# A change to a kernel

A Trainium2 kernel in Tile. Each change is traced through the code before it is run; then its result is given, and at the end why.

## The inputs

From the reference program:

~~~python
kernel_name = 'mk_conv_seq_d2_conv_nchw512_101b3e'
~~~

The reference program's inputs, by name, type and shape:

~~~text
x: float32 [8, 512, 32, 32]
L0_conv_gn_w: float32 [512]
L0_conv_gn_b: float32 [512]
L0_conv_qkv_w: float32 [1536, 512]
L0_conv_qkv_b: float32 [1536]
L0_conv_proj_w: float32 [512, 512]
L0_conv_proj_b: float32 [512]
L1_conv_wq: float32 [512, 512]
L1_conv_wk: float32 [512, 512]
L1_conv_wv: float32 [512, 512]
L1_conv_wo: float32 [512, 512]
L1_conv_ln_w: float32 [512]
L1_conv_ln_b: float32 [512]
~~~

## The kernel

This version passes the check below. Parts that the changes do not touch are left out, as marked.

~~~python
from contextlib import ExitStack
import concourse.bass as bass
# ... lines 3 to 14 stand in the diff
PSUM = bass.MemoryType.PSUM
DRAM = bass.MemoryType.DRAM
P = 128
B = 8
C = 512
N = 1024
CT = C // P
NB = N // P
NH = 2
HALF = N // NH
HEADS = 8
HD = 64
NPAIR = HEADS // 2
GROUP = 16
TOP = 256
RT = TOP // P
GN_EPS = 1e-5
LN_EPS = 1e-5
QK_SCALE = HD ** -0.5
SEL_SCALE = C ** -0.5
CLIP = 80.0
XT = 4
BLOCK = 32
# ... lines 38 to 87 stand in the diff
    for word in text.split():
        name = word.rstrip("+-")
        ahead = word.count("+") - word.count("-")
        kind = name.rstrip("0123456789")
        steps.append((kind, ahead, int(name[len(kind):] or 0)))
    return steps
@with_exitstack
# ... lines 95 to 106 left out
    wkT: bass.AP,
    wvT: bass.AP,
    woT: bass.AP,
    ln_w: bass.AP,
    ln_b: bass.AP,
    out: bass.AP,
):
# ... lines 114 to 120 stand in the diff
        t = const.tile([P, cols], F32, tag=name, name=name)
        nc.scalar.dma_start(t, src)
        return t
    def rsqrt(pool, ve, cols, name):
        y = pool.tile([P, cols], F32, tag="rs_y", name=f"rs_y_{name}")
        h = pool.tile([P, cols], I32, tag="rs_h", name=f"rs_h_{name}")
        nc.vector.tensor_scalar(h, ve.bitcast(I32), 1, None, ALU.logical_shift_right)
        nc.vector.tensor_scalar(y.bitcast(I32), h, -1, RSQRT_GUESS, ALU.mult, ALU.add)
        t = pool.tile([P, cols], F32, tag="rs_t", name=f"rs_t_{name}")
        for three in (3.0, 12.0, 768.0):
            nc.vector.tensor_mul(t, y, y)
            nc.vector.tensor_mul(t, t, ve)
            nc.vector.scalar_tensor_tensor(y, t, three, y, ALU.subtract, ALU.mult)
        return y, -1.0 / 8192.0
    xp = ctx.enter_context(tc.tile_pool(name="xp", bufs=1))
    wide = ctx.enter_context(tc.tile_pool(name="wide", bufs=1))
    keep_pool = ctx.enter_context(tc.tile_pool(name="r1", bufs=2))
    qp = ctx.enter_context(tc.tile_pool(name="qp", bufs=1))
    x_dram = [dram.tile([N, C], F32, tag=f"sx{b}", name=f"sx{b}") for b in range(B)]
# ... lines 140 to 166 stand in the diff
            if b % 2:
                x1[b] = [qk_tile(tag, i, f"x1_{b}_{tag}{i}") for tag in "qk" for i in range(2)]
# ... lines 169 to 179 stand in the diff
            w[name] = t[:, :, ts(i, C)]
        for c in range(CT):
            load_x1(0, c)
        for name, src in (("q", wqT), ("k", wkT)):
            nc.sync.dma_start(w[name], src.rearrange("(k p) o -> p k o", p=P))
    tiles, pools, x1, w = {}, {"r1": keep_pool}, {}, {}
    def qk_tile(tag, i, name):
        return qp.tile([P, N], F32, tag=f"{tag}{i}", name=name)
    def bank(key):
        if key not in tiles:
            tiles[key] = pools["g"].tile(
                [P, C], F32, tag="g", name="b_" + "_".join(map(str, key))
            )
        return tiles[key]
    def get(pool, key, shape, tag, bufs, dtype=F32):
        if key not in tiles:
# ... lines 196 to 209 stand in the diff
                tiles["R", b] = pools["up"].tile([P, NB, C], F32, tag=f"R{b % 3}", name=f"R_{b}")
            else:
                tiles["R", b] = xp.tile([P, CT, N], F32, tag="x0", name=f"R_{b}").rearrange(
# ... lines 213 to 290 stand in the diff
        nc.scalar.copy(get("r1", ("V", b, j), [P, C], "xT", XT), tiles["pv", b, j])
    def vput(b, j):
        nc.scalar.dma_start(rows_at(v_dram[b], j), tiles["V", b, j])
    def residual(b, j):
        r = rows(b)[:, j, :]
        nc.gpsimd.tensor_add(r, r, tiles["V", b, j])
    def place(b, _):
        cnt = tiles["count", b]
# ... lines 299 to 310 stand in the diff
            t = get("rp", ("pick", b, nb), [P, TOP], "pick", NB, BF16)
            nc.vector.tensor_scalar(
                t, iota_f, tiles["place", b][:, nb : nb + 1], None, ALU.is_equal
            )
    def holder(b, _):
        pn = bank(("pn", b))
# ... lines 317 to 328 stand in the diff
        def step(b, _):
            t = get(pool, (name, b), [P, RT, C], name, 2)
            for rb in range(RT):
                nc.gpsimd.indirect_dma_start(
                    t[:, rb, :], None, src[b][:, :],
                    bass.IndirectOffsetOnAxis(
                        ap=tiles["who", b][:, rb : rb + 1], axis=0
                    ),
                    bounds_check=N - 1, oob_is_err=False,
                )
        return step
    def selt(b, j):
        pt = bank(("st", b, j)).rearrange("p (a n) -> p a n", n=TOP)
# ... lines 342 to 344 left out
                    pt[:, a, ts(rb, P)], tiles["sel", b][:, rb, ts(2 * j + a, P)], ident
                )
    def selk(b, j):
# ... lines 348 to 350 left out
            tiles["st", b, j].rearrange("p (a n) -> p a n", n=TOP),
        )
    def qk(b, i):
        which, rb = divmod(i, RT)
# ... lines 355 to 360 left out
    def stats(b, i):
        which, rb = divmod(i, RT)
        bs = pools["mp"].tile([P, 6], F32, tag="bs", name=f"lbs_{b}_{i}", bufs=4)
# ... lines 364 to 371 left out
            get("mp", ("sd", b, which), [P, RT], "sd", 4), tiles["ve", b, which], AF.Sqrt
# ... lines 373 to 386 left out
        which, rb = divmod(i, RT)
# ... lines 388 to 395 left out
        pt = bank(("nt", b, i)).rearrange("p (a n) -> p a n", n=TOP)
# ... lines 397 to 400 left out
                    tiles["rows", b, which][:, rb, ts(2 * c2 + a, P)], ident,
# ... lines 402 to 404 left out
        pt = tiles["nt", b, i].rearrange("p (a n) -> p a n", n=TOP)
# ... lines 406 to 413 left out
        if ("sc", b) not in tiles:
            bank(("sc", b))
        psc = tiles["sc", b].rearrange("p (a n) -> p a n", n=TOP)
# ... lines 417 to 422 left out
        psc = tiles["sc", b].rearrange("p (a n) -> p a n", n=TOP)
        fin = pools["mp"].tile([P, RT, TOP], F32, tag="sfin", name=f"sfin_{b}", bufs=1)
# ... lines 425 to 432 left out
        s, den = tiles["s", b], get("mp", ("den", b), [P, RT], "den", 2)
        for rb in range(RT):
# ... lines 435 to 438 left out
    def inv(b, _):
        nc.vector.reciprocal(tiles["den", b], tiles["den", b])
    def probt(b, _):
        pt = bank(("ppt", b)).rearrange("p (a n) -> p a n", n=TOP)
# ... lines 443 to 447 left out
    def probk(b, _):
# ... lines 449 to 452 left out
    def att(b, rb):
# ... lines 454 to 459 left out
    def attk(b, rb):
# ... lines 461 to 463 left out
            tiles["sel", b][:, rb, :], ALU.mult, ALU.add,
        )
    def attput(b, _):
        nc.sync.dma_start(
            a_dram[b].rearrange("(r p) c -> p r c", p=P), tiles["att", b]
        )
    def fetch(b, j):
        nc.gpsimd.indirect_dma_start(
            rows(b)[:, j, :], None, a_dram[b][:, :],
            bass.IndirectOffsetOnAxis(ap=tiles["at", b][:, j : j + 1], axis=0),
            bounds_check=TOP - 1, oob_is_err=False,
# ... lines 475 to 484 stand in the diff
        h, g = divmod(i, 2)
        t = tiles["Y", b, i].rearrange("p (s n) -> p s n", n=P)
        d = out[b, ts(g, C // 2), ts(h, HALF)].rearrange("(s q) n -> q s n", q=BLOCK)
# ... lines 488 to 505 stand in the diff
        with ExitStack() as st:
            for name, bufs in (("tp", 4), ("rp", 2), ("up", 1), ("mp", 2)):
                pools[name] = st.enter_context(tc.tile_pool(name=f"{name}_1", bufs=bufs))
            pools["g"] = st.enter_context(tc.tile_pool(name="ps_g1", bufs=8, space=PSUM))
            order = in_order(BATCH)
            steps = [
                (name, t + ahead, i) for t in range(-2, B - 2) for name, ahead, i in order
                if 0 <= t + ahead and (t + ahead or name not in EARLY)
                and (t + ahead != 1 or name != "load")
# ... lines 515 to 519 left out
    def layer0():
        with ExitStack() as st:
            wpool = st.enter_context(tc.tile_pool(name="w0", bufs=1))
            vp = st.enter_context(tc.tile_pool(name="vp", bufs=2))
            op = st.enter_context(tc.tile_pool(name="op0", bufs=NPAIR + 2))
            ep = st.enter_context(tc.tile_pool(name="ep", bufs=14))
            mp = st.enter_context(tc.tile_pool(name="mp0", bufs=1))
            ap = st.enter_context(tc.tile_pool(name="ap", bufs=2))
            rp = st.enter_context(tc.tile_pool(name="rp0", bufs=2))
            sp = st.enter_context(tc.tile_pool(name="sp", bufs=2))
            ps_m = st.enter_context(tc.tile_pool(name="ps_m", bufs=1, space=PSUM))
            ps_s = st.enter_context(tc.tile_pool(name="ps_s", bufs=2, space=PSUM))
            ps_a = st.enter_context(tc.tile_pool(name="ps_a", bufs=1, space=PSUM))
            ps_g = st.enter_context(tc.tile_pool(name="ps_g", bufs=1, space=PSUM))
# ... lines 534 to 538 left out
            hs = {0: load_x(0)}
            gw = vector_of(gn_w, CT, "gw")
            gb = vector_of(gn_b, CT, "gb")
            wqkv = wide.tile([P, CT, 3 * C], F32, tag="w3", name="wqkv")
# ... lines 543 to 546 left out
            wp = wpool.tile([P, CT, C], F32, tag="wp", name="wp")
# ... lines 548 to 592 left out
            def norm_factors(b):
                gm, (rstd, factor) = gns[b][0], rsqrt(sp, groups.pop(b), CT, f"gn{b}")
                sc = sp.tile([P, CT], F32, tag="gsc", name=f"gsc_{b}")
# ... lines 596 to 600 left out
            def norm_apply(b, c):
                xt = hs[b]
                sc, sh = gns[b]
# ... lines 604 to 607 left out
            NORM = {
# ... lines 609 to 615 left out
            NORM1 = {
                (-1, "sub", 3): [(norm_stats, 0)], (-1, "take", 0): [(norm_stats, 1)],
                (-1, "inv", 0): [(norm_stats, 2)], (0, "max", 6): [(norm_stats, 3)],
            }
            def norms(t, name, j):
                for b in {t // (NPAIR * NH) + 1, (t + 4) // (NPAIR * NH) + 1}:
                    at = t - (b - 1) * NPAIR * NH
                    if 0 < b < B:
                        todo = NORM.get((at, name, j), []) if b > 1 or at >= 0 else []
                        if b == 1:
# ... lines 626 to 641 stand in the diff
                    nc.scalar.activation(
                        all_[p][:, ts(hf, HALF)], pq, AF.Identity, bias=bqkv[:, ot : ot + 1],
                    )
                return fill, empty
            def v_tokens(m, part):
                b, hm = divmod(m, NPAIR // 2)
# ... lines 648 to 657 stand in the diff
                        vs[m] = vp.tile([P, NB, 2 * P], F32, tag="v", name=f"v_{m}")
                    nc.scalar.copy(
                        vs[m][:, ts(part, 2), :], pv.rearrange("p (a c) -> p a c", c=2 * P)
                    )
                return fill, empty
# ... lines 663 to 678 stand in the diff
                    xr = rp.tile([P, HALF], F32, tag="xr", name=f"xr_{b}_{mt}_{hf}")
                nc.sync.dma_start(xr, x[b, ts(mt, P), ts(hf, HALF)])
                resid[b, mt, hf] = xr
            pb = wpool.tile([P, CT], F32, tag="pb", name="pb")
            def bias_row():
                def fill(pt):
                    for k in range(CT):
                        nc.tensor.matmul(
                            pt, bqkv[:, 2 * CT + k : 2 * CT + k + 1].broadcast_to([P, P]),
                            wp[:, k, :], start=(k == 0), stop=(k == CT - 1),
                        )
                def empty(pt):
                    resid["row"] = rp.tile([P, C], F32, tag="xr", name="bias_row")
                    nc.scalar.copy(resid["row"], pt)
                return fill, empty
            def bias_columns():
                def fill(pt):
# ... lines 696 to 698 left out
                def empty(pt):
# ... lines 700 to 703 left out
            def side(t):
                todo = []
                p, hf = divmod(t, NH)
                b, at = divmod(t, NPAIR * NH)
                m, part = divmod(t, 2 * NH)
                if hf == 0 and p + 1 < PAIRS:
                    todo += [project(p + 1, 1, h) for h in (1, 0)]
                if hf == 1 and p + 2 < PAIRS:
                    todo += [project(p + 2, 0, h) for h in (1, 0)]
                if m + 1 < PAIRS // 2:
                    todo.append(v_tokens(m + 1, part))
# ... lines 715 to 721 stand in the diff
                    todo.append((bias_row, bias_columns)[t - 2]())
# ... lines 723 to 735 stand in the diff
                def fill(pt):
                    for c in range(CT):
                        nc.tensor.transpose(pt[:, ts(c, P)], pair[:, c, ts(mt, P)], ident)
                def empty(pt):
                    if "wvn" not in tiles:
# ... lines 741 to 750 stand in the diff
                def fill(pt):
                    for mt in range(CT):
                        nc.tensor.matmul(
                            pt, tiles["wvn"][:, mt, ts(c, P)], tiles["pair"][:, mt, C:],
                            start=(mt == 0), stop=(mt == CT - 1),
                        )
                def empty(pt):
                    nc.scalar.copy(w["vo"][:, c, :], pt)
# ... lines 759 to 769 stand in the diff
                def fill(pv):
                    tiles["pv", 0, j] = pv
                    vo(0, j)
                def empty(pv):
                    vkeep(0, j)
                    vput(0, j)
                    residual(0, j)
                return fill, empty
            sides, banks = {}, {}
            def fill(t, i):
# ... lines 780 to 784 left out
            def empty(t, i):
                if (t, i) in banks:
                    sides[t][i][1](banks.pop((t, i)))
            def scores(t, j):
                p, hf = divmod(t, NH)
                sc = ps_s.tile([P, 2, HALF], F32, tag="s", name=f"sc_{t}_{j}")
# ... lines 791 to 798 left out
            def keep(t, j):
# ... lines 800 to 806 left out
            def turn(t, _):
                m = high.pop(t)
                r = sp.tile([P, BLOCKS], F32, tag="quarter", name=f"quarter_{t}")
                for hh in range(2):
                    th = keep_pool.tile([P, C], F32, tag="xT", name=f"mT_{t}_{hh}", bufs=XT)
                    nc.vector.transpose(th, m[:, hh, :])
                    nc.vector.tensor_reduce(
                        r[:, ts(hh, BLOCKS // 2)], th.rearrange("p (s k) -> p s k", k=BLOCK),
                        AX.X, ALU.max,
                    )
# ... lines 817 to 823 stand in the diff
                nc.vector.tensor_reduce(
                    neg, four.rearrange("s a q -> s q a"), AX.X, ALU.max, negate=True
                )
                d = dram.tile([2, BLOCKS // 2, BLOCK], F32, tag="neg", name=f"negd_{t}", bufs=4)
                nc.sync.dma_start(d.rearrange("h s q -> (h s) q"), neg)
                high[t] = []
                for hh in range(2):
                    nb = keep_pool.tile([P, C], F32, tag="xT", name=f"nb_{t}_{hh}", bufs=XT)
                    flat = d[hh].rearrange("s q -> (s q)").unsqueeze(0)
                    nc.sync.dma_start(nb, flat.to_broadcast([P, HALF]))
                    high[t].append(nb)
            def spread(t, _):
# ... lines 836 to 843 left out
            def add(t, j):
# ... lines 845 to 847 left out
            def values(t, j):
                p, hf = divmod(t, NH)
# ... lines 850 to 858 left out
            def total(t, _):
                den = ps_s.tile([P, 2, HALF], F32, tag="s", name=f"den_{t}")
# ... lines 861 to 885 left out
            def divide(t, _):
                p, hf = divmod(t, NH)
                if hf == 0:
                    os[p] = op.tile([P, N], F32, tag="o", name=f"o_{p}")
# ... lines 890 to 902 left out
            def also(step):
                if count_of[0] in (4, 7, 10, 13, 16):
                    pt = ps_g.tile([P, HALF], F32, tag="g", name=f"last_{count_of[0]}")
                else:
                    pt = ps_s.tile([P, 2, HALF], F32, tag="s", name=f"last_{count_of[0]}")[:, 0, :]
                step[0](pt)
                flush()
                last.append((step[1], pt))
                count_of[0] += 1
            def flush():
                while last:
                    end, pt = last.pop()
# ... lines 915 to 924 stand in the diff
                    hs[b + 2] = load_x(b + 2)
                if b == B - 1 and at == 0:
                    pair = tiles["pair"] = xp.tile([P, CT, N], F32, tag="x0", name="pair")
                    for i, src in enumerate((wvT, woT)):
                        nc.sync.dma_start(
                            pair[:, :, ts(i, C)], src.rearrange("(k p) o -> p k o", p=P)
# ... lines 931 to 933 left out
                if 0 < b < B and at < CT:
                    load_residual(b - 1, at, 0)
                if 0 < b < B and 1 <= at <= CT:
                    load_residual(b - 1, at - 1, 1)
                if t == UNITS - 1:
                    for mt in range(3):
                        load_residual(B - 1, mt, 0, spare(f"xr_last_{mt}")[:, :HALF])
                    for c in range(CT):
                        load_x1(1, c)
            outs = [(CT - 1, 0)] + [(mt, 1) for mt in range(CT)]
            def begin_layer1():
# ... lines 945 to 963 stand in the diff
                for i, one in enumerate(outs):
# ... lines 965 to 977 stand in the diff
                mean_sum(0, ps_g.tile([P, HALF], F32, tag="g", name="pm_0"))
                mean_take(0)
                spread_of(0)
                variance_sum(0, ps_g.tile([P, HALF], F32, tag="g", name="pv_0"))
                variance_take(0)
                norm_factors(0)
                for c in range(CT):
                    norm_apply(0, c)
# ... lines 986 to 995 stand in the diff
                    if step == "empty":
                        end, pt = pending.pop(0)
                        end(pt)
                    else:
                        pool, tag = ((ps_g, "g"), (ps_a, "av"))[len(firsts) % 2]
                        firsts.append(step)
                        pt = pool.tile([P, HALF], F32, tag=tag, name=f"first_{len(firsts)}")
                        step[0](pt)
                        pending.append((step[1], pt))
# ... lines 1005 to 1009 left out
                for t in range(-max(ahead for _, ahead, _ in order), UNITS + 1):
# ... lines 1011 to 1014 left out
                    for name, ahead, j in order:
                        late = name in ("den", "take", "inv", "div") and t + ahead == UNITS - 1
                        if 0 <= t + ahead < UNITS and not late:
                            STEPS[name](t + ahead, j)
                        for step in FIRST_STEPS.get((t, name, j), []):
                            first(step)
                        norms(t, name, j)
# ... lines 1022 to 1028 stand in the diff
    layer0()
    layer1()
def kernel(**inputs):
    import numpy as _np
    import concourse.bacc as _bacc
    import concourse.tile as _tile
    from concourse import mybir as _mybir
    from concourse.bass_utils import run_bass_kernel_spmd as _run
# ... lines 1037 to 1069 left out
~~~

## The check

Each version is built for the chip and then run in the instruction-level simulator with its race detector on. The run must end, and the outputs must be finite and agree with the reference within bounds. A version can fail by a data race, a semaphore race, a deadlock, NaN or inf, wrong values, a read of memory that it has not written, or a refusal by the build. The simulator fills memory that was never written with NaN and refuses most reads of bytes that still belong to an earlier tile. Tile gives a tile its slot at its first write; tiles of one tag take their slots in the order in which the code first writes them, while other ready work may be reordered; a deadlock over slots is found when the kernel is built.

## Change 1, to the kernel above

~~~diff
--- before.py
+++ after.py
@@ -3,12 +3,11 @@
 import concourse.tile as tile
 from concourse import mybir
 from concourse.bass import ts
-from concourse.masks import make_identity, make_lower_triangular
+from concourse.masks import make_identity
 from concourse._compat import with_exitstack
 F32 = mybir.dt.float32
 BF16 = mybir.dt.bfloat16
 I32 = mybir.dt.int32
-U32 = mybir.dt.uint32
 AF = mybir.ActivationFunctionType
 ALU = mybir.AluOpType
 AX = mybir.AxisListType
@@ -38,50 +37,50 @@
 BLOCKS = 2 * HALF // BLOCK
 Q = P // BLOCK
 J = HALF // P
-PIECES = 4
 ET = mybir.EngineType
 ORDERED = {ET.PE, ET.DVE, ET.Activation, ET.Pool, ET.SP}
 F32_MAX = 3.4028234663852886e38
 RSQRT_GUESS = 0x5F3759DF
 SLOT = """
-fill1 max5+ sc3+ spread empty1 max2+ sub1 exp1 sub0 sub2 sc6+ fill0 exp0 keep3+ div- val1 sub5
-add1 max3+ val0 exp2 max6+ exp5 val2 sub6 add2 empty0 keep6+ sub3 val5 sub7 exp6 fill3+ add5
-sc4+ exp3 sub4 empty3+ add6 exp7 sc7+ max4+ exp4 keep4+ add3 max7+ fill2+ keep7+ turn+ neg+
-sc0++ add7 sc1++ val3 keep0++ val6 val4 val7 keep1++ add4 den max1++ empty2+ fill4 take inv
-sc5++ sc2++ keep5++ empty4 keep2++
+fill1 max5+ keep2+ max2+ spread val3- val4- sc7+ empty1 sub0 sub1 exp0 sub5 exp1 sc6+ exp5
+sub4 fill0 div- val5 exp4 add1 add4 max6+ sub2 keep7+ max7+ empty0 sub7 sub6 exp2 val0 keep6+
+exp7 sub3 val1 fill3+ empty3+ sc3+ sc4+ add5 fill4 add2 val2 exp6 max3+ val7 keep3+ max4+ add6
+turn+ add7 keep4+ neg+ val6 exp3 sc0++ empty4 add3 keep0++ sc1++ fill2 max1++ den keep1++ take
+empty2 inv sc5++ sc2++ keep5++
 """
 BATCH = """
-load2++ vkeep4 count0 place scale3- pick1 vkeep3 resid5 scale1- normt0- load0++ vo1+ scale0-
-vkeep1+ score0- vkeep6+ resid4 pick0 score1- holder vo0+ vput3 load3++ square5+ who getx vo2+
-square7+ square6+ square4+ clip- rget0+ exp- probt- load1++ selt1 probk- vput4 inv- selt0
-att1- att0- turn2++ selk1 selk0 square0+ resid3 store0-- store1-- square2+ atget- attk1-
-square1+ square3+ vkeep0+ attk0- finite+ turn3++ qk2 qk3 turn0++ resid6+ stats2 nput+ vkeep2+
-stats3 resid1+ vput0+ var1 qk0 root1 qk1 attput- nget+ rput2++ turn1++ factor1 vo7+ fetch7-
-vput1+ stats0 fetch4- norm2 count7+ fetch5- vput6+ norm3 vkeep7+ rput3++ vo3+ fetch6- count2+
-atput stats1 var0 rput0++ root0 vo5+ fetch1- fetch0- normt2 rput1++ vkeep5+ vput5+ count4+
-normt3 factor0 fetch3- fetch2- count1+ resid2+ vput2+ back2- back3- store2- back0- scale2
-vput7+ count3+ store3- vo4+ back1- rget1++ norm0 getv norm1 count5+ resid7+ normt1 count6+
-vo6++ resid0+
+load0 load1 load2 load3 row0 square0 keep0 row1 square1 keep1 row2 square2 keep2 row3 square3
+keep3 row4 square4 keep4 row5 square5 keep5 row6 square6 keep6 row7 square7 keep7 put0 put1
+finite nput nget vo0 vkeep0 vput0 resid0 count0 vo1 vkeep1 vput1 resid1 count1 vo2 vkeep2
+vput2 resid2 count2 vo3 vkeep3 vput3 resid3 count3 vo4 vkeep4 vput4 resid4 count4 vo5 vkeep5
+vput5 resid5 count5 vo6 vkeep6 vput6 resid6 count6 vo7 vkeep7 vput7 resid7 count7 place pick0
+pick1 holder who getx getv selt0 selk0 selt1 selk1 qk0 qk1 stats0 stats1 qk2 qk3 stats2 stats3
+var0 var1 root0 root1 factor0 factor1 norm0 norm1 norm2 norm3 normt0 normt1 normt2 normt3
+scale0 scale1 scale2 scale3 score0 score1 clip exp inv probt probk att0 attk0 att1 attk1
+attput fetch0 fetch1 fetch2 fetch3 fetch4 fetch5 fetch6 fetch7 back0 store0 back1 store1 back2
+store2 back3 store3
 """
 END = """
-normt0-- vkeep3- vkeep4- rget0 resid5- scale1-- count0- scale0-- place- vput4- atput- scale3--
-pick0- atget-- vo2 vkeep6 square4 square3 square2 resid3- square6 score0-- atget- vput6
-square7 square0 square5 score1-- pick1- holder- square1 store0--- who- vo3 vput3- clip--
-finite vo7 nput resid4- vo1 vo0 getx- vkeep2 selt0- nget exp-- probt-- resid6 inv-- count5
-count6 vkeep3 probk-- resid3 resid2 vput2 count1 count4 selt1- vkeep0 vo4 count3 vput0 count0
-count7 att0-- vkeep1 vkeep7 att1-- count2 selk1- place selk0- pick0 vput3 pick1 qk3- qk2- qk1-
-holder getv- attk1-- vkeep4 resid0 qk0- attk0-- store1--- who stats2- vput1 vo5 stats3- var1-
-stats1- atput getx root1- attput-- stats0- var0- fetch1-- factor1- root0- selt0 fetch2--
-norm2- norm3- factor0- fetch3-- norm1- selt1 norm0- selk0 fetch0-- atget selk1 normt3- normt2-
-normt0- scale2- vkeep5 scale0- vput7 scale3- vput5 back1-- normt1- scale1- qk3 vput4 fetch4--
-qk2 stats3 score0- score1- qk1 fetch5-- stats2 var1 back0-- clip- root1 stats1 factor1
-fetch6-- exp- norm2 norm3 qk0 stats0 getv probt- fetch7-- resid1 var0 probk- normt3 root0 inv-
-factor0 scale3 att1- back2-- normt2 norm1 norm0 att0- scale2 resid4 normt0 attk0- attk1-
-normt1 scale0 scale1 attput- store1-- back3-- fetch4- store0-- score1 resid5 fetch3- score0
-fetch6- clip exp probt probk fetch2- store2-- store3-- fetch0- fetch5- inv att1 att0 attk1
-fetch7- attk0 resid7 fetch1- back2- attput fetch3 back0- back1- back3- fetch1 fetch0 store2-
-fetch2 store1- store0- fetch5 fetch6 fetch4 store3- fetch7 back1 back0 store1 back2 store0
-back3 store2 store3
+load0- load1- load2- load3- row0- square0- keep0- row1- square1- keep1- row2- square2- keep2-
+row3- square3- keep3- row4- square4- keep4- row5- square5- keep5- row6- square6- keep6- row7-
+square7- keep7- put0- put1- finite- nput- nget- vo0- vkeep0- vput0- resid0- count0- vo1-
+vkeep1- vput1- resid1- count1- vo2- vkeep2- vput2- resid2- count2- vo3- vkeep3- vput3- resid3-
+count3- vo4- vkeep4- vput4- resid4- count4- vo5- vkeep5- vput5- resid5- count5- vo6- vkeep6-
+vput6- resid6- count6- vo7- vkeep7- vput7- resid7- count7- place- pick0- pick1- holder- who-
+getx- getv- selt0- selk0- selt1- selk1- qk0- qk1- stats0- stats1- qk2- qk3- stats2- stats3-
+var0- var1- root0- root1- factor0- factor1- norm0- norm1- norm2- norm3- normt0- normt1-
+normt2- normt3- scale0- scale1- scale2- scale3- score0- score1- clip- exp- inv- probt- probk-
+att0- attk0- att1- attk1- attput- fetch0- fetch1- fetch2- fetch3- fetch4- fetch5- fetch6-
+fetch7- back0- store0- back1- store1- back2- store2- back3- store3- load0 load1 load2 load3
+row0 square0 keep0 row1 square1 keep1 row2 square2 keep2 row3 square3 keep3 row4 square4 keep4
+row5 square5 keep5 row6 square6 keep6 row7 square7 keep7 put0 put1 finite nput nget vo0 vkeep0
+vput0 resid0 count0 vo1 vkeep1 vput1 resid1 count1 vo2 vkeep2 vput2 resid2 count2 vo3 vkeep3
+vput3 resid3 count3 vo4 vkeep4 vput4 resid4 count4 vo5 vkeep5 vput5 resid5 count5 vo6 vkeep6
+vput6 resid6 count6 vo7 vkeep7 vput7 resid7 count7 place pick0 pick1 holder who getx getv
+selt0 selk0 selt1 selk1 qk0 qk1 stats0 stats1 qk2 qk3 stats2 stats3 var0 var1 root0 root1
+factor0 factor1 norm0 norm1 norm2 norm3 normt0 normt1 normt2 normt3 scale0 scale1 scale2
+scale3 score0 score1 clip exp inv probt probk att0 attk0 att1 attk1 attput fetch0 fetch1
+fetch2 fetch3 fetch4 fetch5 fetch6 fetch7 back0 store0 back1 store1 back2 store2 back3 store3
 """
 def in_order(text):
     steps = []
@@ -114,7 +113,7 @@
     nc = tc.nc
     const = ctx.enter_context(tc.tile_pool(name="const", bufs=1))
     dram = ctx.enter_context(tc.tile_pool(name="dram", bufs=1, space=DRAM))
-    x1_dram = [dram.tile([C, N], F32, tag=f"x1d{b}", name=f"x1d{b}") for b in range(B)]
+    x1_dram = [dram.tile([P, CT, N], F32, tag=f"x1d{b}", name=f"x1d{b}") for b in range(B)]
     ident = const.tile([P, P], F32, tag="ident", name="ident")
     make_identity(nc, ident)
     def vector_of(src, cols, name):
@@ -140,27 +139,28 @@
     v_dram = [dram.tile([N, C], F32, tag=f"sv{b}", name=f"sv{b}") for b in range(B)]
     a_dram = [dram.tile([TOP, C], F32, tag=f"sa{b}", name=f"sa{b}") for b in range(B)]
     n_dram = [dram.tile([N], F32, tag=f"sn{b}", name=f"sn{b}") for b in range(B)]
-    at_dram = [dram.tile([N], U32, tag=f"st{b}", name=f"st{b}") for b in range(B)]
-    before = const.tile([P, P], F32, tag="before", name="before")
+    before = const.tile([P, HALF + J], BF16, tag="before", name="before")
     iota_f = const.tile([P, TOP], F32, tag="iota_f", name="iota_f")
-    token = const.tile([P, NB, 2], BF16, tag="token", name="token")
+    token = const.tile([P, NB, 3], BF16, tag="token", name="token")
     def constants():
         w["ln_w"] = vector_of(ln_w, CT, "lw")
         w["ln_b"] = vector_of(ln_b, CT, "lb")
-        make_lower_triangular(nc, before, val=1.0, diag=False)
+        nc.gpsimd.memset(before, 1.0)
+        nc.gpsimd.affine_select(
+            out=before, in_=before, compare_op=ALU.is_ge, fill=0.0, base=J - 1,
+            pattern=[[-1, HALF + J]], channel_multiplier=J,
+        )
         nc.gpsimd.iota(
             iota_f, pattern=[[1, TOP]], base=0, channel_multiplier=0,
             allow_small_or_imprecise_dtypes=True,
         )
-        part = const.tile([P, 2, NB], F32, tag="part", name="part")
-        nc.gpsimd.iota(
-            part[:, 0, :], pattern=[[0, NB]], base=0, channel_multiplier=1,
-            allow_small_or_imprecise_dtypes=True,
-        )
-        nc.gpsimd.iota(
-            part[:, 1, :], pattern=[[P, NB]], base=0, channel_multiplier=0,
-            allow_small_or_imprecise_dtypes=True,
-        )
+        part = const.tile([P, 3, NB], F32, tag="part", name="part")
+        for i, (h_step, j_step, p_step) in enumerate(((0, 0, J), (0, 1, 0), (HALF, 0, 0))):
+            nc.gpsimd.iota(
+                part[:, i, :].rearrange("p (h j) -> p h j", h=NH),
+                pattern=[[h_step, NH], [j_step, J]], base=0, channel_multiplier=p_step,
+                allow_small_or_imprecise_dtypes=True,
+            )
         nc.vector.tensor_copy(token, part.rearrange("p k a -> p a k"))
     def load_x1(b, c):
         if b not in x1:
@@ -169,11 +169,7 @@
             else:
                 t = xp.tile([P, CT, N], F32, tag="x1", name=f"x1_{b}")
                 x1[b] = [t[:, i, :] for i in range(CT)]
-        for a in range(Q):
-            nc.sync.dma_start(
-                x1[b][c][ts(a, BLOCK), :],
-                x1_dram[b][a * P + c * BLOCK : a * P + (c + 1) * BLOCK, :],
-            )
+        nc.sync.dma_start(x1[b][c], x1_dram[b][:, c, :])
     def load_layer1():
         t = wide.tile([P, CT, 3 * C], F32, tag="w3", name="w1")
         for i, (name, src) in enumerate((("q", wqT), ("k", wkT), ("vo", None))):
@@ -196,14 +192,12 @@
             name = "_".join(map(str, key))
             tiles[key] = pools[pool].tile(shape, dtype, tag=tag, name=name, bufs=bufs)
         return tiles[key]
-    def tokens_of(t, j):
-        return t.rearrange("c (h p j) -> c h j p", h=NH, j=J)[:, j // J, j % J, :]
+    def row(b, j):
+        pt = bank(("pt", b, j))
+        for c in range(CT):
+            nc.tensor.transpose(pt[:, ts(c, P)], x1[b][c][:, ts(j, P)], ident)
     def rows_at(d, j):
         return d.rearrange("(h p j) c -> h j p c", h=NH, j=J)[j // J, j % J]
-    def by_tile(t, c):
-        return t.rearrange("p (a m q) -> p m a q", a=Q, m=CT)[:, c]
-    def place_of(d):
-        return d.rearrange("(h p j) -> p h j", h=NH, j=J)
     def rows(b):
         if ("R", b) not in tiles:
             if b % 3:
@@ -213,78 +207,61 @@
                     "p c (a n) -> p (c a) n", n=C
                 )
         return tiles["R", b]
-    def piece(key):
-        t = pools["tp"].tile([P, N], F32, tag="T", name="_".join(map(str, key)))
-        tiles[key] = t
-        return t
-    def turn(b, u):
-        t = piece(("T", b, u)).rearrange("p (s c q) -> p c s q", c=CT, q=BLOCK)
-        for c in range(CT):
-            nc.vector.transpose(
-                t[:, c], x1[b][c][:, ts(u, N // 4)].rearrange("p (s r) -> p s r", r=BLOCK)
-            )
-    def rput(b, u):
-        t = tiles["T", b, u].rearrange("p (s n) -> p s n", n=P)
-        d = x_dram[b][ts(u, N // 4), :].rearrange("(s r) c -> r s c", r=BLOCK)
-        for a in range(Q):
-            nc.sync.dma_start(d[:, :, ts(a, P)], t[ts(a, BLOCK)])
-    def rget(b, h):
-        nc.sync.dma_start(
-            rows(b)[:, ts(h, J), :],
-            x_dram[b][ts(h, HALF), :].rearrange("(p j) c -> p j c", j=J),
-        )
-    def square(b, j, src=None):
+    def square(b, j):
         norm = get("r1", ("norm", b), [P, NB], "norm", 2)
         sq = keep_pool.tile([P, C], F32, tag="sq", name=f"sq_{b}_{j}", bufs=1)
-        nc.scalar.activation(
-            sq, rows(b)[:, j, :] if src is None else src, AF.Square,
-            accum_out=norm[:, j : j + 1],
+        nc.scalar.activation(sq, tiles["pt", b, j], AF.Square, accum_out=norm[:, j : j + 1])
+    def keep_row(b, j):
+        nc.scalar.copy(rows(b)[:, j, :], tiles["pt", b, j])
+    def put(b, h):
+        nc.sync.dma_start(
+            x_dram[b][ts(h, HALF), :].rearrange("(p j) c -> p j c", j=J),
+            rows(b)[:, ts(h, J), :],
         )
     def finite(b, _):
         norm = tiles["norm", b]
         fin = keep_pool.tile([P, NB], F32, tag="fin", name=f"fin_{b}")
         nc.vector.tensor_scalar(fin, norm, 0.0, F32_MAX, ALU.max, ALU.min)
-        nc.vector.scalar_tensor_tensor(fin, norm, F32_MAX, fin, ALU.is_le, ALU.mult)
-        tiles["fin", b] = fin
+        col = get("r1", ("col", b), [P, NB], "col", 2)
+        nc.vector.scalar_tensor_tensor(col, norm, F32_MAX, fin, ALU.is_le, ALU.mult)
     def nput(b, _):
         nc.sync.dma_start(
-            place_of(n_dram[b]), tiles["fin", b].rearrange("p (h j) -> p h j", h=NH)
+            n_dram[b].rearrange("(h p j) -> p h j", h=NH, j=J),
+            tiles["col", b].rearrange("p (h j) -> p h j", h=NH),
         )
     def nget(b, _):
         nc.sync.dma_start(
             get("rp", ("imp", b), [P, N], "imp", 1), n_dram[b].unsqueeze(0).to_broadcast([P, N])
         )
-        nc.sync.dma_start(
-            get("r1", ("col", b), [P, NB], "col", 2), n_dram[b].rearrange("(a p) -> p a", p=P)
-        )
-    def count(b, j):
+    def count(b, i):
         cnt = get("r1", ("count", b), [P, 3, NB], "count", 2)
         imps = tiles["imp", b]
-        mine = tiles["col", b][:, j : j + 1]
-        lo, hi = j * P, (j + 1) * P
+        mine = tiles["col", b][:, i : i + 1]
+        h, j = divmod(i, J)
+        own = slice(h * HALF, h * HALF + HALF)
         junk = tiles.get("junk")
         if junk is None:
-            junk = pools["rp"].tile([P, N], F32, tag="junk", name=f"junk_{b}_{j}", bufs=1)
-        if lo:
+            junk = pools["rp"].tile([P, N], F32, tag="junk", name=f"junk_{b}_{i}", bufs=1)
+        if h:
             nc.vector.tensor_scalar(
-                junk[:, :lo], imps[:, :lo], mine, None, ALU.is_ge, ALU.add,
-                accum_out=cnt[:, 0, j : j + 1],
+                junk[:, :HALF], imps[:, :HALF], mine, None, ALU.is_ge, ALU.add,
+                accum_out=cnt[:, 0, i : i + 1],
             )
         else:
-            nc.vector.memset(cnt[:, 0, 0:1], 0.0)
+            nc.vector.memset(cnt[:, 0, i : i + 1], 0.0)
         nc.vector.tensor_scalar(
-            junk[:, lo:], imps[:, lo:], mine, None, ALU.is_gt, ALU.add,
-            accum_out=cnt[:, 1, j : j + 1],
+            junk[:, h * HALF :], imps[:, h * HALF :], mine, None, ALU.is_gt, ALU.add,
+            accum_out=cnt[:, 1, i : i + 1],
         )
         nc.vector.scalar_tensor_tensor(
-            junk[:, lo:hi], imps[:, lo:hi], mine, before, ALU.is_equal, ALU.mult,
-            accum_out=cnt[:, 2, j : j + 1],
+            junk[:, own], imps[:, own], mine, before[:, J - j : J - j + HALF],
+            ALU.is_equal, ALU.mult, accum_out=cnt[:, 2, i : i + 1],
         )
     def vo(b, j):
         pv = bank(("pv", b, j))
         for k in range(CT):
             nc.tensor.matmul(
-                pv, tokens_of(x1[b][k], j), w["vo"][:, k, :],
+                pv, x1[b][k][:, ts(j, P)], w["vo"][:, k, :],
                 start=(k == 0), stop=(k == CT - 1),
             )
     def vkeep(b, j):
@@ -299,12 +276,7 @@
         t = get("rp", ("place", b), [P, NB], "place", 2)
         nc.vector.tensor_add(t, cnt[:, 0, :], cnt[:, 1, :])
         nc.vector.tensor_add(t, t, cnt[:, 2, :])
-        nc.vector.tensor_copy(get("rp", ("to", b), [P, NB], "to", 2, U32), t)
-    def atput(b, _):
-        nc.sync.dma_start(at_dram[b].rearrange("(a p) -> p a", p=P), tiles["to", b])
-    def atget(b, _):
-        t = get("rp", ("at", b), [P, NB], "at", 4, U32)
-        nc.sync.dma_start(t.rearrange("p (h j) -> p h j", h=NH), place_of(at_dram[b]))
+        nc.vector.tensor_copy(get("rp", ("at", b), [P, NB], "at", 4, mybir.dt.uint32), t)
     def pick(b, j):
         for i in range(NB // 2):
             nb = j * (NB // 2) + i
@@ -317,12 +289,12 @@
         for rb in range(RT):
             for nb in range(NB):
                 nc.tensor.matmul(
-                    pn[:, ts(rb, 2)], tiles["pick", b, nb][:, ts(rb, P)], token[:, nb, :],
+                    pn[:, ts(rb, 3)], tiles["pick", b, nb][:, ts(rb, P)], token[:, nb, :],
                     start=(nb == 0), stop=(nb == NB - 1),
                 )
     def who(b, _):
         f = pools["rp"].tile([P, RT], F32, tag="who", name=f"who_{b}")
-        pn = tiles["pn", b][:, : 2 * RT].rearrange("p (r k) -> p r k", k=2)
+        pn = tiles["pn", b][:, : 3 * RT].rearrange("p (r k) -> p r k", k=3)
         nc.vector.tensor_reduce(f, pn, AX.X, ALU.add)
         nc.vector.tensor_copy(get("rp", ("who", b), [P, RT], "holder", 2, mybir.dt.uint32), f)
     def gather(name, pool, src):
@@ -475,10 +447,11 @@
         )
     def back(b, i):
         h, g = divmod(i, 2)
-        t = piece(("Y", b, i)).rearrange("p (s k j) -> p j s k", k=BLOCK, j=J)
+        t = pools["tp"].tile([P, N], F32, tag="T", name=f"Y_{b}_{i}")
+        tiles["Y", b, i] = t
         for j in range(J):
             nc.vector.transpose(
-                t[:, j],
+                t.rearrange("p (s k j) -> p j s k", k=BLOCK, j=J)[:, j],
                 rows(b)[:, h * J + j, ts(g, C // 2)].rearrange("p (s q) -> p s q", q=BLOCK),
             )
     def store(b, i):
@@ -488,18 +461,17 @@
         for a in range(Q):
             nc.sync.dma_start(d[:, :, ts(a, P)], t[ts(a, BLOCK)])
     STEPS1 = {
-        "turn": turn, "rput": rput, "rget": rget, "square": square, "finite": finite,
-        "nput": nput, "nget": nget, "count": count, "vo": vo, "vkeep": vkeep, "vput": vput,
-        "resid": residual, "place": place, "atput": atput, "atget": atget, "pick": pick,
-        "holder": holder, "who": who, "getx": gather("sel", "mp", x_dram),
-        "getv": gather("vs", "mp", v_dram), "selt": selt,
-        "selk": selk, "qk": qk, "stats": stats, "var": var, "root": root, "factor": factor, "norm": normal,
-        "normt": normt, "scale": scale, "score": score, "clip": clip, "exp": exp, "inv": inv,
-        "probt": probt, "probk": probk, "att": att, "attk": attk, "attput": attput,
-        "fetch": fetch, "back": back, "store": store, "load": load_x1,
+        "load": load_x1, "row": row, "square": square, "keep": keep_row, "put": put,
+        "finite": finite, "nput": nput, "nget": nget, "count": count, "vo": vo, "vkeep": vkeep,
+        "vput": vput, "resid": residual, "place": place, "pick": pick, "holder": holder,
+        "who": who, "getx": gather("sel", "mp", x_dram), "getv": gather("vs", "mp", v_dram),
+        "selt": selt, "selk": selk, "qk": qk, "stats": stats, "var": var, "root": root,
+        "factor": factor, "norm": normal, "normt": normt, "scale": scale, "score": score,
+        "clip": clip, "exp": exp, "inv": inv, "probt": probt, "probk": probk, "att": att,
+        "attk": attk, "attput": attput, "fetch": fetch, "back": back, "store": store,
     }
     EARLY = {
-        "load", "turn", "rput", "rget", "square", "finite", "nput", "nget", "count", "vo",
+        "load", "row", "square", "keep", "put", "finite", "nput", "nget", "count", "vo",
         "vkeep", "vput", "resid",
     }
     def layer1():
@@ -626,16 +598,18 @@
                             todo = todo + NORM1.get((at, name, j), [])
                         for step, *which in todo:
                             step(b, *which)
+            def product(out, wide_, moving, k):
+                for r in (slice(0, HD), slice(HD, P)):
+                    nc.tensor.matmul(
+                        out[r, :], wide_[:, r], moving, start=(k == 0), stop=(k == CT - 1),
+                    )
             def project(p, which, hf):
                 b, hp = divmod(p, NPAIR)
                 all_ = (qs, ks)[which]
                 ot = which * CT + hp
                 def fill(pq):
                     for k in range(CT):
-                        nc.tensor.matmul(
-                            pq, wqkv[:, k, ts(ot, P)], hs[b][:, k, ts(hf, HALF)],
-                            start=(k == 0), stop=(k == CT - 1),
-                        )
+                        product(pq, wqkv[:, k, ts(ot, P)], hs[b][:, k, ts(hf, HALF)], k)
                 def empty(pq):
                     if p not in all_:
                         all_[p] = qk_tile("qk"[which], p % 2, f"{'qk'[which]}_{p}")
@@ -648,10 +622,9 @@
                 def fill(pv):
                     for j in range(2):
                         for k in range(CT):
-                            nc.tensor.matmul(
+                            product(
                                 pv[:, ts(j, 2 * P)], hs[b][:, k, ts(2 * part + j, P)],
-                                wqkv[:, k, 2 * C + hm * 2 * P : 2 * C + (hm + 1) * 2 * P],
-                                start=(k == 0), stop=(k == CT - 1),
+                                wqkv[:, k, 2 * C + hm * 2 * P : 2 * C + (hm + 1) * 2 * P], k,
                             )
                 def empty(pv):
                     if part == 0:
@@ -663,16 +636,19 @@
             def project_out(b, mt, hf):
                 def fill(po):
                     for k in range(CT):
-                        nc.tensor.matmul(
-                            po, wp[:, k, ts(mt, P)], os[b * NPAIR + k][:, ts(hf, HALF)],
-                            start=(k == 0), stop=(k == CT - 1),
-                        )
+                        product(po, wp[:, k, ts(mt, P)], os[b * NPAIR + k][:, ts(hf, HALF)], k)
                 def empty(po):
                     xr = resid.pop((b, mt, hf))
+                    if b < B - 1:
+                        t = keep_pool.tile([P, C], F32, tag="sq", name=f"xo_{b}_{mt}_{hf}", bufs=1)
+                    else:
+                        t = spare(f"xo_{mt}_{hf}")[:, :HALF]
                     nc.vector.scalar_tensor_tensor(
-                        xr, po, pb[:, mt : mt + 1], xr, ALU.add, ALU.add,
+                        t.rearrange("c (j p) -> c j p", j=J), po.rearrange("c (p j) -> c j p", j=J),
+                        pb[:, mt : mt + 1], xr.rearrange("c (p j) -> c j p", j=J),
+                        ALU.add, ALU.add,
                     )
-                    nc.sync.dma_start(x1_dram[b][ts(mt, P), ts(hf, HALF)], xr)
+                    nc.sync.dma_start(x1_dram[b][:, mt, ts(hf, HALF)], t)
                 return fill, empty
             def load_residual(b, mt, hf, xr=None):
                 if xr is None:
@@ -715,7 +691,7 @@
                 if b and 1 <= at <= CT:
                     todo += [project_out(b - 1, at - 1, h) for h in range(NH)]
                 if t == 0:
-                    todo[2:] = [v_tokens(0, 1), project(1, 0, 0), project(1, 0, 1)]
+                    todo[2:] = [project(1, 0, 1), project(1, 0, 0)]
                 if t == 1:
                     todo.append(v_tokens(1, 0))
                 if 2 <= t <= 3:
@@ -723,13 +699,13 @@
                 if t == UNITS - 4:
                     todo.insert(2, turned_values(0))
                 if t == UNITS - 3:
-                    todo = [joint(0), turned_values(3), turned_values(2), turned_values(1), joint(3)]
+                    todo = [turned_values(3), turned_values(2), joint(2), turned_values(1), joint(1)]
                 if t == UNITS - 2:
-                    todo = [token_rows(1), token_rows(0), joint(2), joint(1), token_rows(2)]
+                    todo = [token_rows(0), joint(3), token_values(0), joint(0), token_rows(2)]
                 if t == UNITS - 1:
                     todo = [
-                        token_values(2), token_rows(3), token_values(1), token_values(0),
-                        project_out(B - 1, 0, 0),
+                        token_values(2), token_values(1), project_out(B - 1, 0, 0),
+                        token_rows(1), token_values(3),
                     ]
                 return todo
             def turned_values(mt):
@@ -741,10 +717,7 @@
                         tiles["wvn"] = vp.tile([P, NB, 2 * P], F32, tag="v", name="wvn").rearrange(
                             "p (m a) c -> p m (a c)", m=CT
                         )
-                    nc.scalar.copy(
-                        tiles["wvn"][:, mt, :].rearrange("p (m a q) -> p m a q", a=Q, m=CT),
-                        pt.rearrange("p (a m q) -> p m a q", a=Q, m=CT),
-                    )
+                    nc.scalar.copy(tiles["wvn"][:, mt, :], pt)
                 pair = tiles["pair"]
                 return fill, empty
             def joint(c):
@@ -759,11 +732,11 @@
                 return fill, empty
             def token_rows(j):
                 def fill(pt):
-                    for c in range(CT):
-                        nc.tensor.transpose(by_tile(pt, c), tokens_of(x1[0][c], j), ident)
+                    tiles["pt", 0, j] = pt
+                    row(0, j)
                 def empty(pt):
-                    square(0, j, pt)
-                    nc.scalar.copy(rows(0)[:, j, :], pt)
+                    square(0, j)
+                    keep_row(0, j)
                     nc.scalar.dma_start(rows_at(x_dram[0], j), rows(0)[:, j, :])
                 return fill, empty
             def token_values(j):
@@ -817,7 +790,7 @@
                 high[t] = r
             def negate(t, _):
                 r = high.pop(t)
-                four = sp.tile([BLOCKS, P // BLOCK, BLOCK], F32, tag="four", name=f"four_{t}")
+                four = sp.tile([BLOCKS, P // BLOCK, BLOCK], F32, tag="four", name=f"four_{t}", bufs=1)
                 for a in range(P // BLOCK):
                     nc.vector.transpose(four[:, a, :], r[ts(a, BLOCK), :])
                 neg = sp.tile([BLOCKS, BLOCK], F32, tag="neg", name=f"neg_{t}")
@@ -915,10 +888,6 @@
                     end(pt)
             def spare(name):
                 return ep.tile([P, 2, HALF], F32, tag="e", name=name).rearrange("p a n -> p (a n)")
-            def count_first(j):
-                tiles["junk"] = spare(f"junk_{j}")
-                count(0, j)
-                del tiles["junk"]
             def loads(t):
                 b, at = divmod(t, NPAIR * NH)
                 if 0 <= t and at == CT and b + 2 < B:
@@ -945,19 +914,20 @@
                 for one in outs[:2]:
                     load_residual(B - 1, *one)
                 for one in (
-                    project_out(B - 1, 1, 0), project_out(B - 1, 2, 0), token_rows(5),
-                    token_rows(6), token_values(3),
+                    project_out(B - 1, 1, 0), project_out(B - 1, 2, 0), token_rows(4),
+                    token_rows(5), token_values(4),
                 ):
                     also(one)
                 total(UNITS - 1, 0)
                 take(UNITS - 1, 0)
                 invert(UNITS - 1, 0)
-                for one in (token_rows(7), token_values(4), token_values(5)):
+                for one in (token_rows(6), token_rows(7), token_values(5)):
                     also(one)
                 finite(0, 0)
                 nput(0, 0)
                 tiles["imp", 0] = spare("imp_0")
                 nget(0, 0)
+                tiles["junk"] = spare("junk_0")
                 also(token_values(6))
                 flush()
             def finish():
@@ -965,13 +935,14 @@
                     if 0 < i < len(outs) - 1:
                         load_residual(B - 1, *outs[i + 1], spare(f"xr_last_{3 + i}")[:, :HALF])
                     also(project_out(B - 1, *one))
-                    count_first(i)
+                    count(0, i)
                     if i == 0:
                         also(token_values(7))
                         divide(UNITS - 1, 0)
                 flush()
-                for j in range(len(outs), NB):
-                    count_first(j)
+                for i in range(len(outs), NB):
+                    count(0, i)
+                del tiles["junk"]
             with tc.manual_schedule(engines=ORDERED):
                 for c in range(CT):
                     norm_stats(0, c)
@@ -986,10 +957,11 @@
                 FIRST_STEPS = {
                     (-2, "sc", 1): [v_tokens(0, 0)],
                     (-2, "sc", 2): ["empty", project(0, 0, 1)],
-                    (-1, "sc", 6): ["empty", v_tokens(0, 2)],
-                    (-1, "sc", 7): ["empty"],
-                    (-1, "empty", 2): [v_tokens(0, 3)],
-                    (-1, "keep", 2): ["empty"],
+                    (-1, "sc", 7): ["empty", v_tokens(0, 2)],
+                    (-1, "sc", 6): ["empty", v_tokens(0, 1)],
+                    (-1, "keep", 7): ["empty"],
+                    (-1, "sc", 4): [v_tokens(0, 3)],
+                    (-1, "turn", 0): ["empty"],
                 }
                 pending = []
                 def first(step):
@@ -1022,7 +994,7 @@
                         if name == "div":
                             loads(t)
                         if t == UNITS - 1 and (name, j) == ("fill", 1):
-                            also(token_rows(4))
+                            also(token_rows(3))
                     if t == UNITS - 1:
                         begin_layer1()
                 finish()
~~~

### Trace

1. Hunks in order.
   - Imports: `make_lower_triangular` and `U32` go.
   - `SLOT`: reordered, with `val3- val4-`. `BATCH` and `END` become plain sequences.
   - `x1_dram`: `[P, CT, N]`. `at_dram` is dropped.
   - Constants: `before` is BF16 `[P, 516]`; `token` and `part` get three parts.
   - `load_x1`: one DMA.
   - `row`/`square`/`keep_row`/`put` replace `turn`/`rput`/`rget`.
   - `col` is written in `finite`; `count` works by halves; `at` comes straight from `place`; `holder`/`who` use 3 columns.
   - `product` splits matmuls into 64-row outputs.
   - `project_out` writes a permuted tile in `sq` or `spare`.
   - `side`: new lists for t=0 and UNITS-3..UNITS-1. `four` gets bufs=1. The lists in `begin_layer1`, `finish`, `FIRST_STEPS` and the `also` call change.

2. Token order. The output view `c (j p)` takes `po` as `c (p j)`, so column j*128+p of a half holds token 4p+j. `row` transposes `ts(j, P)`, and `rows_at` addresses `(h p j)`, the same token. `put` writes `(p j) c` from `rows(b)[:, ts(h, J), :]`, which matches. Channels are natural in `x1`, `pt` and `wvn`, so `vo` contracts matching rows.

3. Does `before` give the tie rule? It is 1 where 3 + 4p - x >= 0. The slice starts at J-j, so x = y+4-j and the condition is y <= 4p+j-1, strictly earlier tokens. For h=1 the first half uses `is_ge` and the rest `is_gt`; for h=0 count 0 is zeroed. That is correct.

4. `token` parts are 4p (at most 508), j, and 512h, all exact in BF16. `pn[:, ts(rb, 3)]` and the reduction with k=3 agree. Each `rb` group ends before the next one starts, so clearing the bank's bits harms nothing.

5. `product`: both halves use start at k=0 in the same bank. The Trainium skill's PSUM page says a first matmul clears only the quadrants it writes; rows 0-63 are quadrants 0-1 and rows 64-127 are quadrants 2-3, so neither half loses bits. An output start at partition 64 is one of the allowed column positions. In `v_tokens`, j=1 clears bits of j=0 only after j=0's sum is complete.

6. `FIRST_STEPS`. At t=-2: sc1 fills v(0,0), then sc2 empties it and fills project(0,0,1). At t=-1 the order is sc7, sc6, keep7, sc4, turn: empty and v(0,2); empty and v(0,1); empty; v(0,3); empty. Pools alternate av, g, av, g, av. `fill3+` at t=-1 uses g after v(0,1) was emptied at keep7. No slot is held across.

7. Early side steps. For t=0 the list is [project(1,1,1), project(1,1,0), project(1,0,1), project(1,0,0)]; index 3 is filled at iteration -1 and index 2 at 0. `sc0++` for unit 2 comes after indices 0, 1 and 3 are emptied. For t=1, v_tokens(1,0) is index 3 and runs an iteration ahead of part 1 at index 2, so `vs[1]` exists.

8. The `ep` ring. If each `keep` holds one of the 14 `e` slots until its `val` and `add` (bodies left out), the peak is after `keep2+`: two of unit t-1, eight of t, four of t+1, which is 14. `val3- val4-` come before `keep7+`. It fits. The start flags of `values` are in left-out lines.

9. Layer-1 weights at the tail. With fill order 3 (one iteration ahead), 1, 0, 4, 2: tv1 and tv0 run in iteration 60, tv2, tv3, joint0, joint1 and joint2 in iteration 61 after the needed copies, and joint3 first in iteration 62. `R_0` takes the `x0` slot of `pair` at `empty0` of iteration 62, after joint3's fill, so there is no cycle.

10. Now each token's row must be written before its `residual`. Lists: UNITS-2 = `token_rows(0), joint(3), token_values(0), joint(0), token_rows(2)`; UNITS-1 = `token_values(2), token_values(1), project_out(B - 1, 0, 0), token_rows(1), token_values(3)`.
    - j=0: row at index 0, value at index 2 of iteration 62. Good.
    - j=1: row at index 3, an iteration ahead (62); value in 63. Good.
    - j=2: row at index 4 in 62; value in 63. Good.
    - j=3: value at index 4 of UNITS-1, so `fill4` and `empty4` in iteration 63. Where is row 3? `if t == UNITS - 1 and (name, j) == ("fill", 1): also(token_rows(3))`.

11. When does row 3 get written? `also` runs `step[0](pt)`, then `flush()`, and only afterwards `last.append((step[1], pt))`. Its own empty is therefore deferred to the next `also` or `flush`. In the printed code the next such call is the first `also(one)` in `begin_layer1`, called after the SLOT loop of iteration 63. `keep_row(0, 3)`, the only writer of `rows(0)[:, 3, :]` before that residual, is issued there.

12. What does `empty4` of iteration 63 do? `empty(pv)` calls `vkeep(0, 3)`, `vput(0, 3)`, `residual(0, 3)`. The last runs `nc.gpsimd.tensor_add(r, r, tiles["V", b, j])` with r = `rows(0)[:, 3, :]`. In code order it precedes the write, so no dependency on that write can exist; the later copy waits for the add instead. Pool is in `ORDERED`, under the manual schedule.

13. Does anything else fill those bytes? `R_0` is the `xp` tile of tag `x0`, whose slot last held `pair`; rows 0, 1 and 2 are written by then, index 3 is not. The passing version paired `also(token_rows(4))` with `token_values(4)` in `begin_layer1`, after the flush. A hidden flush could sit in the left-out body of `fill` or the left-out lines of the loop; none is printed.

14. Remaining: rows 4 to 7 are emptied before values 4 to 7 in `begin_layer1` and `finish`; `finite` follows `token_rows(7)`, emptied by `also(token_values(5))`. `junk` and `imp` come from `spare` and are set before `count`. In layer 1 the plain sequences meet every producer before its reader, and batch 0's `EARLY` steps are skipped.

15. Weighing: the constants, layout and matmul split close. The one fault met on every schedule is the in-place add on row tile 3 of batch 0 before its first write, reading bytes of `R_0` never written under that tile and last owned by `pair`. The simulator should refuse this read before wrong values could reach an output. Left-out lines are the only doubt.

Verdict before the run: it reads memory that it has not written, or goes out of bounds (chance of passing: 6 in 100).

### Result

The version read memory that it had not written, or went out of bounds.

~~~text
RuntimeError: Attempt to read data for sbuf tensor R_0_11974 (id: 1566) accessed memory that's potentially conflicting with
  - pair_10866 (line 896, id: 1421)
~~~

## Trying a fix

Steps 10 to 13 found this fault: the read of `R_0` is the add of `residual(0, 3)`, and `pair` still owns those bytes. A repair must empty `token_rows(3)` before `token_values(3)`; exchanging their two places does so without another PSUM tile.

~~~diff
--- before.py
+++ after.py
@@ -706,5 +706,5 @@
                     todo = [
                         token_values(2), token_values(1), project_out(B - 1, 0, 0),
-                        token_rows(1), token_values(3),
+                        token_rows(1), token_rows(3),
                     ]
                 return todo
@@ -995,5 +995,5 @@
                             loads(t)
                         if t == UNITS - 1 and (name, j) == ("fill", 1):
-                            also(token_rows(3))
+                            also(token_values(3))
                     if t == UNITS - 1:
                         begin_layer1()
~~~

Row 3 is now written at `empty4` of the last iteration, and the deferred empty of `token_values(3)` runs at the first `also` in `begin_layer1`, after that write. `w["vo"]` is complete an iteration earlier, and the number of `also` calls stays the same. The `xT` tile of value 3 moves later, still ahead of value 4. The remaining risk is a later fault hidden by this one, in the new layer-1 order or in left-out lines. Chance of passing: 79 in 100.

The patched version passed the check.

The run confirms that exchanging the two places removes the refused read and that no later fault shows in the simulator; the patched version was not run on a chip. The patch cures the fault: row 3 is written before its add. It keeps all of the change except two positions, and value 3's `vkeep`, `vput` and `residual` now wait for `begin_layer1`. That no left-out line flushes earlier was assumed by the try. The try's "last iteration" is iteration `UNITS - 1`, the last one in which `empty4` runs; the loop goes on to `t == UNITS`, after `begin_layer1`.

## Why change 1 failed

The deciding rule, that most reads of bytes still belonging to an earlier tile are refused, is the check's. The message does not name the row; the pass after moving only row 3 and value 3 bears that reading out.

A chip would be harmed (not run): by the code, the add would use stale `pair` data, then `keep_row` would overwrite it, losing the value term for those of row tile 3's 128 tokens of batch 0 that `fetch` does not replace later.

In the passing kernel, `also(token_rows(4))` was deferred likewise, but `token_values(4)` came late in `begin_layer1`, after that flush.

The trace in hindsight. The verdict before the run was right. Steps 10 to 12 decided it, and step 13 named the earlier owner. Step 13 lists too few places for a hidden flush: the left-out bodies of other steps, such as `values` and `add`, also run between that `also` and `empty4`. Recounted: peak of 2 + 8 + 4 = 14 `e` slots, iterations 60 to 62 for the turned values and joints, and rows 0, 1 and 2 written before `empty4`. Step 6 (pool used by `fill`, and whether the left-out lines before the loop call `first`), step 8 (what frees an `e` slot) and step 13 (no hidden flush) rested on left-out bodies. The message, with the pass after the exchange, settles step 13's doubt; the patched version's pass closes the doubts on `product` and the early fills for the simulator only; that the `ep` ring fits was already shown when change 1 was built.

To carry over. When steps are reassigned between a list with explicit empties and a helper that defers a step's empty to its next call, check for each consumer that the producer's empty, not just its fill, is issued first.
